# A change to a kernel

A Trainium2 kernel in Tile. Each change is traced through the code before it is run; then its result is given, and at the end why.

## The inputs

The reference program's inputs, by name, type and shape:

~~~text
L0_attn_x: float32 [2, 1024, 512]
L0_attn_ln_gamma: float32 [512]
L0_attn_ln_beta: float32 [512]
L0_attn_W_in: float32 [512, 8]
L0_attn_b_in: float32 [8]
L0_attn_decay_logit: float32 [8]
L0_attn_W_out: float32 [8, 512]
L0_attn_b_out: float32 [512]
L0_attn_D_skip: float32 [512]
L0_attn_W_down: float32 [512, 8]
L0_attn_b_down: float32 [8]
L0_attn_W_up: float32 [8, 512]
L0_attn_b_up: float32 [512]
L0_ffn_W1: float32 [2048, 512]
L0_ffn_W2: float32 [512, 2048]
L0_ffn_W3: float32 [2048, 512]
L1_attn_W_qkv: float32 [1536, 512]
L1_attn_b_qkv: float32 [1536]
L1_attn_W_out: float32 [512, 512]
L1_attn_b_out: float32 [512]
L1_ffn_w_gate: float32 [512, 2048]
L1_ffn_w_up: float32 [512, 2048]
L1_ffn_w_down: float32 [2048, 512]
~~~

## The kernel

This version passes the check below.

~~~python
import math
from contextlib import ExitStack
import concourse.bass as bass
import concourse.tile as tile
from concourse import mybir
from concourse.masks import make_identity
from concourse._compat import with_exitstack
F32 = mybir.dt.float32
BF16 = mybir.dt.bfloat16
AF = mybir.ActivationFunctionType
ALU = mybir.AluOpType
PSUM = bass.MemoryType.PSUM
P = 128
B, S, D = 2, 1024, 512
N = B * S
TT = 512
NTT = N // TT
NJ = TT // P
KC = D // P
HID = 2048
G = 4
GW = HID // G
NC = HID // P
R = 8
NH, HD = 16, 32
HG = NH * HD // P
QT = S // P
EPS = 1e-5
MASKED = -1e30
@with_exitstack
def two_layers(ctx: ExitStack, tc: tile.TileContext, t: dict, out: bass.AP):
    nc = tc.nc
    cst = ctx.enter_context(tc.tile_pool(name="cst", bufs=1))
    res = ctx.enter_context(tc.tile_pool(name="res", bufs=1))
    wp = ctx.enter_context(tc.tile_pool(name="wp", bufs=1))
    sm = ctx.enter_context(tc.tile_pool(name="sm", bufs=3))
    ps = ctx.enter_context(tc.tile_pool(name="ps", bufs=2, space=PSUM))
    def ps_wide(name):
        return ps.tile([P, 2, 512], F32, tag="wide", name=name, bufs=3)
    def ps_out(name):
        return ps.tile([P, 512], F32, tag="out", name=name, bufs=2)
    def ps_tr(name):
        return ps.tile([P, 4, P], F32, tag="wide", name=name, bufs=3)
    x1 = [res.tile([P, NJ, D], F32, tag=f"x1_{i}", name=f"x1_{i}") for i in range(NTT)]
    def load_x(i):
        nc.sync.dma_start(
            out=x1[i], in_=t["x"][i * TT : (i + 1) * TT, :].rearrange("(j p) d -> p j d", p=P)
        )
    def load_cols(w, g, tag, pool=wp):
        sb = pool.tile([P, KC, GW], F32, tag=tag, name=f"{tag}_{w}_{g}", bufs=1)
        nc.sync.dma_start(
            out=sb,
            in_=t[w][:, g * GW : (g + 1) * GW].rearrange("(k p) h -> p k h", p=P),
        )
        return sb
    load_x(0)
    w1 = {0: load_cols("W1T", 0, "wA")}
    w3 = {0: load_cols("W3T", 0, "wB")}
    load_x(1)
    ident = cst.tile([P, P], F32, name="ident")
    make_identity(nc, ident)
    mhalf = cst.tile([P, 4], F32, name="mhalf")
    nc.gpsimd.memset(mhalf, -0.5)
    bqk = cst.tile([P, 2 * HG], F32, name="bqk")
    nc.scalar.dma_start(out=bqk, in_=t["bqk"])
    def rstd_of(mv, n, name):
        ve = sm.tile([P, 4], F32, tag="ve", name=f"ve_{name}")
        nc.vector.tensor_scalar_add(ve[:, :n], mv[:, :n, 1], EPS)
        rs = sm.tile([P, 4], F32, tag="rs", name=f"rs_{name}")
        nc.gpsimd.tensor_tensor(rs[:, :n], ve[:, :n], mhalf[:, :n], ALU.pow)
        return rs
    def normalize(dst, src, n, name):
        st = sm.tile([P, 4, 6], F32, tag="st", name=f"st_{name}")
        mv = sm.tile([P, 4, 2], F32, tag="mv", name=f"mv_{name}")
        for j in range(n):
            nc.vector.bn_stats(st[:, j, :], src[:, j, :])
            nc.vector.bn_aggr(mv[:, j, :], st[:, j, :])
        rs = rstd_of(mv, n, name)
        for j in range(n):
            nc.vector.tensor_scalar(
                dst[:, j, :], src[:, j, :], mv[:, j, 0:1], rs[:, j : j + 1],
                ALU.subtract, ALU.mult,
            )
    def transpose_rows(dst, src, n, j0, name):
        for j in range(n):
            pt = ps_tr(f"pt_{name}_{j}")
            for k in range(KC):
                nc.tensor.transpose(pt[:, k, :], src[:, j, k * P : (k + 1) * P], ident)
            d = dst[:, :, (j0 + j) * P : (j0 + j + 1) * P]
            if j % 2:
                nc.scalar.copy(d, pt)
            else:
                nc.vector.tensor_copy(d, pt)
    def gate_up(h, wa, wb, xt, c, name):
        gu = ps_wide(f"gu_{name}_{c}")
        for half, w in ((0, wa), (1, wb)):
            for k in range(KC):
                nc.tensor.matmul(
                    gu[:, half, :], w[:, k, c * P : (c + 1) * P], xt[:, k, :],
                    start=(k == 0), stop=(k == KC - 1),
                )
        nc.scalar.activation(h[:, c, :], gu[:, 0, :], AF.Silu)
        nc.vector.tensor_mul(h[:, c, :], h[:, c, :], gu[:, 1, :])
    def down(h, wd, i, name, store=False):
        for j in range(NJ):
            po = ps_out(f"po_{name}_{j}")
            for c in range(4):
                nc.tensor.matmul(
                    po, h[:, c, j * P : (j + 1) * P], wd[c],
                    start=(c == 0), stop=(c == 3),
                )
            nc.vector.tensor_add(x1[i][:, j, :], x1[i][:, j, :], po)
            if store:
                r = i * TT + j * P
                nc.sync.dma_start(out=out[r : r + P, :], in_=x1[i][:, j, :])
    xt = {}
    with tc.tile_pool(name="a", bufs=1) as a:
        def bcast(name, pool=a):
            sb = pool.tile([P, D], F32, name=f"{name}_bc")
            nc.scalar.dma_start(out=sb, in_=t[name].partition_broadcast(P))
            return sb
        def per_row(name):
            sb = a.tile([R, 1], F32, name=f"{name}_sb")
            nc.scalar.dma_start(out=sb, in_=t[name])
            return sb
        def thin(name):
            sb = a.tile([P, KC, R], F32, name=f"{name}_sb")
            nc.scalar.dma_start(out=sb, in_=t[name])
            return sb
        def with_bias(w, b):
            sb = a.tile([R + 1, D], F32, name=f"{w}_aug")
            nc.scalar.dma_start(out=sb[:R, :], in_=t[w])
            nc.scalar.dma_start(out=sb[R : R + 1, :], in_=t[b])
            return sb
        gamma, beta, dskip = bcast("gamma"), bcast("beta"), bcast("dskip")
        w_in, w_down = thin("W_in"), thin("W_down")
        b_in, b_down, dlogit = per_row("b_in"), per_row("b_down"), per_row("decay")
        wo_aug, wup_aug = with_bias("W_out", "b_out"), with_bias("W_up", "b_up")
        decay = a.tile([R, 1], F32, name="decay_sig")
        nc.scalar.activation(decay, dlogit, AF.Sigmoid)
        had = ident
        step = 1
        while step < P:
            nxt = a.tile([P, P], F32, tag="had", name=f"had{step}", bufs=2)
            v0 = had.rearrange("p (n two h) -> p n two h", two=2, h=step)
            v1 = nxt.rearrange("p (n two h) -> p n two h", two=2, h=step)
            nc.vector.tensor_add(v1[:, :, 0, :], v0[:, :, 0, :], v0[:, :, 1, :])
            nc.vector.tensor_sub(v1[:, :, 1, :], v0[:, :, 0, :], v0[:, :, 1, :])
            had = nxt
            step *= 2
        w2h = res.tile([P, NC, D], F32, tag="big", name="w2h")
        def fwht_w2(q):
            cols = slice(q * P, (q + 1) * P)
            raw = a.tile([P, NC, P], F32, tag="hid", name=f"w2raw_{q}", bufs=2)
            nc.scalar.dma_start(
                out=raw, in_=t["W2T"][:, cols].rearrange("(c p) d -> p c d", p=P)
            )
            bufs = [
                a.tile([P, NC, P], F32, tag=tag, name=f"w2{tag}_{q}") for tag in ("xp", "y")
            ]
            for k in range(2):
                pw = ps_wide(f"pw_{q}_{k}")
                for m in range(2):
                    c = 8 * k + 4 * m
                    nc.tensor.matmul(
                        pw[:, m, :], had, raw[:, c : c + 4, :], start=True, stop=True
                    )
                nc.scalar.activation(
                    bufs[0][:, 8 * k : 8 * k + 8, :].rearrange("p c d -> p (c d)"),
                    pw.rearrange("p m d -> p (m d)"), AF.Copy, scale=1.0 / math.sqrt(HID),
                )
            src = bufs[0]
            for n, step in enumerate((1, 2, 4, 8)):
                dst = w2h[:, :, cols] if n == 3 else bufs[(n + 1) % 2]
                v0 = src.rearrange("p (n two h) d -> p n two h d", two=2, h=step)
                v1 = dst.rearrange("p (n two h) d -> p n two h d", two=2, h=step)
                nc.vector.tensor_add(v1[:, :, 0], v0[:, :, 0], v0[:, :, 1])
                nc.vector.tensor_sub(v1[:, :, 1], v0[:, :, 0], v0[:, :, 1])
                src = dst
        xn = {}
        def ln_in(i):
            xn[i] = a.tile([P, NJ, D], F32, tag="xn", name=f"xn_{i}", bufs=2)
            normalize(xn[i], x1[i], NJ, f"a{i}")
            xt[i] = res.tile([P, KC, TT], F32, tag=f"xt_{i}", name=f"xt0_{i}")
            transpose_rows(xt[i], xn[i], NJ, 0, f"a{i}")
        def affine(v):
            nc.gpsimd.tensor_mul(v, v, gamma.unsqueeze(1).to_broadcast([P, NJ, D]))
            nc.gpsimd.tensor_add(v, v, beta.unsqueeze(1).to_broadcast([P, NJ, D]))
        def rank8(w, src, name):
            srct = a.tile([P, KC, TT], F32, tag="srct", name=f"srct_{name}")
            transpose_rows(srct, src, NJ, 0, name)
            pu = ps_tr(f"pu_{name}").rearrange("p k c -> p (k c)")
            for k in range(KC):
                nc.tensor.matmul(
                    pu[:R, :], w[:, k, :], srct[:, k, :], start=(k == 0), stop=(k == KC - 1)
                )
            return pu
        def expand(y, ht, w, name):
            for j in range(NJ):
                pe = ps_tr(f"pe_{name}_{j}").rearrange("p k c -> p (k c)")
                nc.tensor.matmul(pe, ht[:, j * P : (j + 1) * P], w, start=True, stop=True)
                nc.vector.tensor_add(y[:, j, :], y[:, j, :], pe)
        scan = {}
        def branch(i):
            xp = a.tile([P, NJ, D], F32, tag="xp", name=f"xp_{i}")
            normalize(xp, xn[i], NJ, f"b{i}")
            affine(xp)
            pu = rank8(w_in, xp, f"u{i}")
            u = a.tile([R, TT], F32, tag="u", name=f"u_{i}")
            nc.scalar.activation(u, pu[:R, :], AF.Identity, bias=b_in)
            ht = a.tile([R + 1, TT], F32, tag="ht", name=f"ht_{i}", bufs=2)
            nc.gpsimd.memset(ht, 1.0)
            first = (i * TT) % S == 0
            nc.vector.tensor_tensor_scan(
                ht[:R, :], decay.to_broadcast([R, TT]), u,
                0.0 if first else scan[i - 1][:R, TT - 1 : TT], ALU.mult, ALU.add,
            )
            scan[i] = ht
            y = a.tile([P, NJ, D], F32, tag="y", name=f"y_{i}")
            nc.gpsimd.tensor_mul(y, xp, dskip.unsqueeze(1).to_broadcast([P, NJ, D]))
            nc.gpsimd.tensor_add(y, y, xn[i])
            expand(y, ht, wo_aug, f"o{i}")
            yp = a.tile([P, NJ, D], F32, tag="xp", name=f"yp_{i}")
            normalize(yp, y, NJ, f"c{i}")
            affine(yp)
            pf = rank8(w_down, yp, f"f{i}")
            hf = a.tile([R + 1, TT], F32, tag="hf", name=f"hf_{i}")
            nc.gpsimd.memset(hf, 1.0)
            nc.scalar.activation(hf[:R, :], pf[:R, :], AF.Relu, bias=b_down)
            expand(y, hf, wup_aug, f"p{i}")
            nc.gpsimd.tensor_add(x1[i], x1[i], y)
        def hidden(g, i):
            h = a.tile([P, 4, TT], F32, tag="hid", name=f"h0_{g}_{i}", bufs=2)
            for c in range(4):
                gate_up(h, w1[g], w3[g], xt[i], c, f"a{g}_{i}")
            return h
        ln_in(0)
        ln_in(1)
        for q in range(4):
            fwht_w2(q)
        load_x(2)
        load_x(3)
        waiting = None
        for g in range(G):
            if g + 1 < G:
                pool = wp if g % 2 else a
                w1[g + 1] = load_cols("W1T", g + 1, "wA", pool)
                w3[g + 1] = load_cols("W3T", g + 1, "wB", pool)
            for i in range(NTT):
                h = hidden(g, i)
                if waiting is not None:
                    wh, wg, wi = waiting
                    down(wh, [w2h[:, 4 * wg + c, :] for c in range(4)], wi, f"a{wg}_{wi}")
                waiting = (h, g, i)
                if g == 0:
                    branch(i)
                    if i + 2 < NTT:
                        ln_in(i + 2)
        wh, wg, wi = waiting
        down(wh, [w2h[:, 4 * wg + c, :] for c in range(4)], wi, f"a{wg}_{wi}")
    wg1 = {0: load_cols("gate", 0, "wA")}
    wu1 = {0: load_cols("up", 0, "wB")}
    with tc.tile_pool(name="b", bufs=1, reuse_waits="tile") as b:
        wqk = {}
        def load_qk(hg):
            wqk[hg] = b.tile([P, KC, 2, P], F32, tag="wqk", name=f"wqk_{hg}", bufs=2)
            for m in range(2):
                nc.sync.dma_start(
                    out=wqk[hg][:, :, m, :],
                    in_=t["WqkvT"][:, m * D + hg * P : m * D + (hg + 1) * P].rearrange(
                        "(k p) c -> p k c", p=P
                    ),
                )
        load_qk(0)
        load_qk(1)
        wv = b.tile([P, KC, D], F32, tag="wvo", name="wv")
        nc.sync.dma_start(
            out=wv, in_=t["WqkvT"][:, 2 * D :].rearrange("(k p) c -> p k c", p=P)
        )
        bv = b.tile([P, HG], F32, name="bv_col")
        nc.scalar.dma_start(out=bv, in_=t["bv"])
        bo = b.tile([P, D], F32, name="bo_bc")
        nc.scalar.dma_start(out=bo, in_=t["bo"].partition_broadcast(P))
        wout = None
        mask = b.tile([P, P], F32, name="mask")
        nc.gpsimd.memset(mask, 0.0)
        nc.gpsimd.affine_select(
            out=mask, in_=mask, compare_op=ALU.is_ge, fill=MASKED,
            base=0, pattern=[[-1, P]], channel_multiplier=1,
        )
        identb = b.tile([P, P], BF16, name="identb")
        nc.vector.tensor_copy(identb, ident)
        onesb = b.tile([P, P], BF16, name="onesb")
        nc.gpsimd.memset(onesb, 1.0)
        ones = b.tile([P, HD], F32, name="ones")
        nc.gpsimd.memset(ones, 1.0)
        parts3 = [b.tile([P, QT, 4, HD], BF16, name=f"parts_{i}") for i in range(2)]
        for z in parts3:
            nc.gpsimd.memset(z, 0.0)
        for i in range(NTT):
            xt[i] = res.tile([P, KC, TT], F32, tag=f"xt_{i}", name=f"xt1_{i}")
            for m in range(2):
                z = b.tile([P, 2, D], F32, tag="pt", name=f"z_{i}_{m}", bufs=4)
                normalize(z, x1[i][:, 2 * m : 2 * m + 2, :], 2, f"d{i}_{m}")
                transpose_rows(xt[i], z, 2, 2 * m, f"d{i}_{m}")
            nc.gpsimd.tensor_add(x1[i], x1[i], bo.unsqueeze(1).to_broadcast([P, NJ, D]))
        att = res.tile([P, HG, N], F32, tag="big", name="att")
        units = [(bb, hg) for bb in range(B) for hg in range(HG)]
        qk, vals = {}, {}
        def project(u, m):
            bb, hg = units[u]
            sb = b.tile([P, S], F32, tag=f"qk{m}", name=f"qk{m}_{u}", bufs=3)
            pq = ps_wide(f"pq_{u}_{m}")
            for n in range(2):
                for k in range(KC):
                    nc.tensor.matmul(
                        pq[:, n, :], wqk[hg][:, k, m, :], xt[2 * bb + n][:, k, :],
                        start=(k == 0), stop=(k == KC - 1),
                    )
            nc.scalar.activation(
                sb, pq.rearrange("p n c -> p (n c)"), AF.Identity,
                bias=bqk[:, m * HG + hg : m * HG + hg + 1],
            )
            qk[u, m] = sb
        def values(bb, n, half):
            if half == 0:
                vals[bb, n] = b.tile([P, NJ, D], F32, tag="v", name=f"v_{bb}_{n}", bufs=3)
            pv = ps_wide(f"pv_{bb}_{n}_{half}")
            for j in range(2):
                c = (2 * half + j) * P
                for k in range(KC):
                    nc.tensor.matmul(
                        pv[:, j, :], xt[2 * bb + n][:, k, c : c + P], wv[:, k, :],
                        start=(k == 0), stop=(k == KC - 1),
                    )
            nc.scalar.copy(vals[bb, n][:, 2 * half : 2 * half + 2, :], pv)
        tops, negs = {}, {}
        def maxima(u, qt, c):
            q, k = qk[u, 0], qk[u, 1]
            if qt == 0:
                tops[u] = sm.tile([P, 2, QT, 4], F32, tag="tops", name=f"tops_{u}", bufs=2)
            e = min((qt + 1) * P - c * 512, 512)
            pair = [ps_wide(f"m_{u}_{qt}_{c}_{p}") for p in range(2)]
            for h in range(4):
                rows = slice(h * HD, (h + 1) * HD)
                nc.tensor.matmul(
                    pair[h // 2][:, h % 2, :e], q[rows, qt * P : (qt + 1) * P],
                    k[rows, c * 512 : c * 512 + e], start=True, stop=True,
                )
            for p in range(2):
                if c == qt // 4:
                    d = pair[p][:, :, e - P : e]
                    nc.vector.tensor_add(d, d, mask.unsqueeze(1).to_broadcast([P, 2, P]))
                nc.vector.tensor_reduce(
                    out=tops[u][:, c, qt, 2 * p : 2 * p + 2], in_=pair[p][:, :, :e],
                    axis=mybir.AxisListType.X, op=ALU.max,
                )
        def shifts(u):
            top = tops.pop(u)
            nc.vector.tensor_tensor(
                top[:, 0, QT // 2 :], top[:, 0, QT // 2 :], top[:, 1, QT // 2 :], ALU.max
            )
            z = parts3[u % 2]
            rest = sm.tile([P, 2, QT, 4], F32, tag="rest", name=f"rest_{u}", bufs=2)
            nc.vector.tensor_scalar_mul(z[:, :, :, 0], top[:, 0], -1.0)
            nc.vector.scalar_tensor_tensor(
                rest[:, 0], top[:, 0], -1.0, z[:, :, :, 0], ALU.mult, ALU.subtract
            )
            nc.vector.tensor_copy(z[:, :, :, 1], rest[:, 0])
            nc.vector.tensor_sub(rest[:, 1], rest[:, 0], z[:, :, :, 1])
            nc.vector.tensor_copy(z[:, :, :, 2], rest[:, 1])
            px = ps.tile([P, QT, P], BF16, tag="wide", name=f"px_{u}", bufs=3)
            for qt in range(QT):
                nc.tensor.transpose(
                    px[:, qt, :], z[:, qt].rearrange("p h e -> p (h e)"), identb
                )
            negs[u] = b.tile([P, S], BF16, tag="neg", name=f"neg_{u}", bufs=2)
            nc.vector.tensor_copy(negs[u], px.rearrange("p t c -> p (t c)"))
        def weights(u, j, kt):
            q, k, neg = qk[u, 0], qk[u, 1], negs[u]
            name = f"{u}_{j}_{kt}"
            s = max(0, kt - 4 * j) * P
            cols = slice(j * 512 + s, (j + 1) * 512)
            pair = [ps_wide(f"s_{name}_{p}") for p in range(2)]
            for h in range(4):
                rows = slice(h * HD, (h + 1) * HD)
                nc.tensor.matmul(
                    pair[h // 2][:, h % 2, s:], k[rows, kt * P : (kt + 1) * P], q[rows, cols],
                    start=True, stop=False,
                )
            for h in range(4):
                rows = slice(h * HD, h * HD + 3)
                nc.tensor.matmul(
                    pair[h // 2][:, h % 2, s:], onesb[rows, :], neg[rows, cols],
                    start=False, stop=True,
                )
            got = []
            for p in range(2):
                pt = b.tile([P, 2, 512], F32, tag="pt", name=f"pt_{name}_{p}", bufs=4)
                nc.scalar.activation(
                    pt[:, :, s:], pair[p][:, :, s:], AF.Exp, scale=1.0 / math.sqrt(HD)
                )
                if kt >= 4 * j:
                    d = pt[:, :, s : s + P]
                    nc.gpsimd.affine_select(
                        out=d, in_=d, compare_op=ALU.is_ge, fill=0.0,
                        base=0, pattern=[[0, 2], [1, P]], channel_multiplier=-1,
                    )
                got.append(pt)
            return u, j, kt, s, got
        held = {}
        def gather(u, j, kt, s, pts):
            bb, hg = units[u]
            if kt == 0:
                held[u, j] = ps_out(f"o_{u}_{j}"), ps_out(f"w_{u}_{j}")
            po, pw = held[u, j]
            last = kt == 4 * j + 3
            v = vals[bb, kt // NJ][:, kt % NJ, hg * P : (hg + 1) * P]
            for dst, w in ((po, None), (pw, ones)):
                for h in range(4):
                    rows = slice(h * HD, (h + 1) * HD)
                    nc.tensor.matmul(
                        dst[rows, s:], v[:, rows] if w is None else w,
                        pts[h // 2][:, h % 2, s:], start=(kt == 0), stop=last,
                        tile_position=(0, h * HD),
                    )
            if last:
                inv = b.tile([P, 512], F32, tag="inv", name=f"inv_{u}_{j}")
                nc.vector.reciprocal(inv, pw)
                o = att[:, hg, bb * S + j * 512 : bb * S + (j + 1) * 512]
                nc.vector.tensor_mul(o, po, inv)
                nc.gpsimd.tensor_scalar_add(o, o, bv[:, hg : hg + 1])
        def load_out():
            nonlocal wout
            wout = b.tile([P, KC, D], F32, tag="wvo", name="wout")
            nc.sync.dma_start(out=wout, in_=t["WoutT"].rearrange("(k p) d -> p k d", p=P))
        def project_out(m):
            po = ps_wide(f"po_{m}")[:, 0, :]
            for k in range(KC):
                nc.tensor.matmul(
                    po, att[:, k, m * P : (m + 1) * P], wout[:, k, :],
                    start=(k == 0), stop=(k == KC - 1),
                )
            r = x1[m // NJ][:, m % NJ, :]
            nc.vector.tensor_add(r, r, po)
        first = [
            (u, qt, c) for u in range(len(units)) for qt in range(QT) for c in range(qt // 4 + 1)
        ]
        second = [
            (u, j, kt) for u in range(len(units)) for j in range(2) for kt in range(4 * j + 4)
        ]
        per, ahead = len(second) // len(units), 14
        between = {}
        for u in range(2, len(units)):
            between.setdefault(per * (u - 2) + 2, []).append((project, u, 0))
            between.setdefault(per * (u - 2) + 6, []).append((project, u, 1))
        for x in range(4):
            between.setdefault(per * 2 + 8 + 3 * x, []).append((values, 1, x // 2, x % 2))
        between.setdefault(per * 2 + 20, []).append((load_out,))
        for m in range(QT):
            between.setdefault(per * 4 + 6 + 4 * m, []).append((project_out, m))
        def do_first(n):
            u, qt, c = first[n]
            maxima(u, qt, c)
            if n + 1 == len(first) or first[n + 1][0] != u:
                shifts(u)
        for m in range(2):
            project(0, m)
        for x in range(4):
            values(0, x // 2, x % 2)
        for n in range(per):
            do_first(n)
            if n in (4, 8):
                project(1, n // 4 - 1)
        for n in range(per, ahead):
            do_first(n)
        behind = None
        for n, (u, j, kt) in enumerate(second):
            now = weights(u, j, kt)
            if behind is not None:
                gather(*behind)
            behind = now
            if n + ahead < len(first):
                do_first(n + ahead)
            for f, *args in between.pop(n, ()):
                if f is project and args[1] == 0:
                    load_qk(units[args[0]][1])
                f(*args)
        gather(*behind)
        for m in range(QT, N // P):
            project_out(m)
    with tc.tile_pool(name="c", bufs=2, reuse_waits="tile") as c_:
        wd_all = res.tile([P, G, 4, D], F32, tag="big", name="wd_all")
        wd = [wd_all[:, g] for g in range(G)]
        def load_down(g):
            nc.scalar.dma_start(
                out=wd[g],
                in_=t["down"][g * GW : (g + 1) * GW, :].rearrange("(p r) d -> p r d", r=4),
            )
        load_down(0)
        def sparse_hidden(g, i):
            name = f"c{g}_{i}"
            h = c_.tile([P, 4, TT], F32, tag="h", name=f"h_{name}")
            for r in range(4):
                gate_up(h, wg1[g], wu1[g], xt[i], r, name)
            ab = c_.tile([P, 4, TT], F32, tag="ab", name=f"ab_{name}")
            nc.scalar.activation(ab, h, AF.Abs)
            pair = ab.rearrange("p (q two) n -> p q two n", two=2)
            hi = c_.tile([P, 2, TT], F32, tag="hi", name=f"hi_{name}")
            lo = c_.tile([P, 2, TT], F32, tag="lo", name=f"lo_{name}")
            first = c_.tile([P, 4, TT], BF16, tag="first", name=f"first_{name}")
            win = first.rearrange("p (q two) n -> p q two n", two=2)
            nc.vector.tensor_tensor(hi, pair[:, :, 0], pair[:, :, 1], ALU.max)
            nc.vector.tensor_tensor(lo, pair[:, :, 0], pair[:, :, 1], ALU.min)
            nc.vector.tensor_tensor(win[:, :, 0], pair[:, :, 0], pair[:, :, 1], ALU.is_ge)
            nc.vector.tensor_tensor(win[:, :, 1], pair[:, :, 0], pair[:, :, 1], ALU.is_lt)
            both = c_.tile([P, 2, TT], BF16, tag="both", name=f"both_{name}")
            nc.vector.tensor_tensor(both[:, 0], lo[:, 0], hi[:, 1], ALU.is_ge)
            nc.vector.tensor_tensor(both[:, 1], lo[:, 1], hi[:, 0], ALU.is_gt)
            way = c_.tile([P, TT], BF16, tag="way", name=f"way_{name}")
            nc.vector.tensor_sub(way, both[:, 0], both[:, 1])
            wide = way.unsqueeze(1).to_broadcast([P, 2, TT])
            nc.vector.tensor_add(first[:, 0:2], first[:, 0:2], wide)
            nc.vector.tensor_sub(first[:, 2:4], first[:, 2:4], wide)
            nc.vector.scalar_tensor_tensor(h, first, 1.0, h, ALU.is_ge, ALU.mult)
            return h
        waiting = None
        for g in range(G):
            if g + 1 < G:
                load_down(g + 1)
            if g + 1 < G:
                pool = wp if g % 2 else c_
                wg1[g + 1] = load_cols("gate", g + 1, "wA", pool)
                wu1[g + 1] = load_cols("up", g + 1, "wB", pool)
            for i in range(NTT):
                h = sparse_hidden(g, i)
                if waiting is not None:
                    wh, wg, wi = waiting
                    down(wh, [wd[wg][:, r, :] for r in range(4)], wi, f"c{wg}_{wi}", wg == G - 1)
                waiting = (h, g, i)
        wh, wg, wi = waiting
        down(wh, [wd[wg][:, r, :] for r in range(4)], wi, f"c{wg}_{wi}", True)
def kernel(**inputs):
    import numpy as np
    import concourse.bacc as bacc
    from concourse.bass_utils import run_bass_kernel_spmd
    v = {name: np.asarray(a) for name, a in inputs.items()}
    def thin(w):
        return w.reshape(KC, P, R).transpose(1, 0, 2)
    def by_member(w):
        return w.reshape(D, G, P, 4).transpose(0, 1, 3, 2).reshape(D, HID)
    b_qkv = v["L1_attn_b_qkv"]
    given = {
        "x": v["L0_attn_x"].reshape(N, D),
        "gamma": v["L0_attn_ln_gamma"],
        "beta": v["L0_attn_ln_beta"],
        "dskip": v["L0_attn_D_skip"],
        "W_in": thin(v["L0_attn_W_in"]),
        "b_in": v["L0_attn_b_in"].reshape(R, 1),
        "decay": v["L0_attn_decay_logit"].reshape(R, 1),
        "W_out": v["L0_attn_W_out"],
        "b_out": v["L0_attn_b_out"].reshape(1, D),
        "W_down": thin(v["L0_attn_W_down"]),
        "b_down": v["L0_attn_b_down"].reshape(R, 1),
        "W_up": v["L0_attn_W_up"],
        "b_up": v["L0_attn_b_up"].reshape(1, D),
        "W1T": v["L0_ffn_W1"].T,
        "W3T": v["L0_ffn_W3"].T,
        "W2T": v["L0_ffn_W2"].T,
        "WqkvT": v["L1_attn_W_qkv"].T,
        "bqk": b_qkv[: 2 * D].reshape(2 * HG, P).T,
        "bv": b_qkv[2 * D :].reshape(HG, P).T,
        "WoutT": v["L1_attn_W_out"].T,
        "bo": v["L1_attn_b_out"],
        "gate": by_member(v["L1_ffn_w_gate"]),
        "up": by_member(v["L1_ffn_w_up"]),
        "down": v["L1_ffn_w_down"],
    }
    nc = bacc.Bacc("TRN2", target_bir_lowering=False, num_devices=1)
    arrays, aps = {}, {}
    for name, a in given.items():
        a = np.ascontiguousarray(a)
        arrays[f"in_{name}"] = a
        aps[name] = nc.dram_tensor(
            f"in_{name}", a.shape, mybir.dt.from_np(a.dtype), kind="ExternalInput"
        ).ap()
    out = nc.dram_tensor("out_x", (N, D), F32, kind="ExternalOutput").ap()
    with tile.TileContext(nc) as tc:
        two_layers(tc, aps, out)
    r = run_bass_kernel_spmd(nc, [arrays], core_ids=[0])
    return r.results[0]["out_x"].reshape(B, S, D)
~~~

## The check

Each version is built for the chip and then run in the instruction-level simulator with its race detector on. The run must end, and the outputs must be finite and agree with the reference within bounds. A version can fail by a data race, a semaphore race, a deadlock, NaN or inf, wrong values, a read of memory that it has not written, or a refusal by the build. The simulator fills memory that was never written with NaN and refuses most reads of bytes that still belong to an earlier tile. Tile gives a tile its slot at its first write; tiles of one tag take their slots in the order in which the code first writes them, while other ready work may be reordered; a deadlock over slots is found when the kernel is built. The race detector takes semaphore waits and drains, with what follows from them, as order. Queue order serves between TensorE's matmuls and transposes, except in the row-tile case below; on another engine it does not order a compute instruction's write after an earlier compute instruction's read, whatever the distance. It also counts as data races, when nothing orders them, two engines on one PSUM bank and 32-partition quadrant, reads included; two matmuls from different row tiles of one tiling mode into one bank and quadrant; and two Pool instructions in which different Q7 cores both read or both write the same 16 partitions, the cores being counted from each operand's start partition. A wait on an engine's compute instruction covers its earlier compute instructions. Most reads of SBUF or PSUM bytes last written under another tensor's name are refused, padding included.

## Change 1, to the kernel above

~~~diff
--- before.py
+++ after.py
@@ -32,13 +32,12 @@
     nc = tc.nc
     cst = ctx.enter_context(tc.tile_pool(name="cst", bufs=1))
     res = ctx.enter_context(tc.tile_pool(name="res", bufs=1))
-    wp = ctx.enter_context(tc.tile_pool(name="wp", bufs=1))
     sm = ctx.enter_context(tc.tile_pool(name="sm", bufs=3))
     ps = ctx.enter_context(tc.tile_pool(name="ps", bufs=2, space=PSUM))
     def ps_wide(name):
         return ps.tile([P, 2, 512], F32, tag="wide", name=name, bufs=3)
-    def ps_out(name):
-        return ps.tile([P, 512], F32, tag="out", name=name, bufs=2)
+    def ps_bank(name, which):
+        return ps.tile([P, 512], F32, tag=f"bank{which}", name=name, bufs=1)
     def ps_tr(name):
         return ps.tile([P, 4, P], F32, tag="wide", name=name, bufs=3)
     x1 = [res.tile([P, NJ, D], F32, tag=f"x1_{i}", name=f"x1_{i}") for i in range(NTT)]
@@ -46,17 +45,14 @@
         nc.sync.dma_start(
             out=x1[i], in_=t["x"][i * TT : (i + 1) * TT, :].rearrange("(j p) d -> p j d", p=P)
         )
-    def load_cols(w, g, tag, pool=wp):
-        sb = pool.tile([P, KC, GW], F32, tag=tag, name=f"{tag}_{w}_{g}", bufs=1)
+    def load_cols(pool, w, g, tag):
+        sb = pool.tile([P, KC, GW], F32, tag=tag, name=f"{tag}_{w}_{g}", bufs=2)
         nc.sync.dma_start(
             out=sb,
             in_=t[w][:, g * GW : (g + 1) * GW].rearrange("(k p) h -> p k h", p=P),
         )
         return sb
     load_x(0)
-    w1 = {0: load_cols("W1T", 0, "wA")}
-    w3 = {0: load_cols("W3T", 0, "wB")}
-    load_x(1)
     ident = cst.tile([P, P], F32, name="ident")
     make_identity(nc, ident)
     mhalf = cst.tile([P, 4], F32, name="mhalf")
@@ -103,7 +99,7 @@
         nc.vector.tensor_mul(h[:, c, :], h[:, c, :], gu[:, 1, :])
     def down(h, wd, i, name, store=False):
         for j in range(NJ):
-            po = ps_out(f"po_{name}_{j}")
+            po = ps_bank(f"po_{name}_{j}", j % 2)
             for c in range(4):
                 nc.tensor.matmul(
                     po, h[:, c, j * P : (j + 1) * P], wd[c],
@@ -115,6 +111,9 @@
                 nc.sync.dma_start(out=out[r : r + P, :], in_=x1[i][:, j, :])
     xt = {}
     with tc.tile_pool(name="a", bufs=1) as a:
+        w1 = {0: load_cols(a, "W1T", 0, "wA")}
+        w3 = {0: load_cols(a, "W3T", 0, "wB")}
+        load_x(1)
         def bcast(name, pool=a):
             sb = pool.tile([P, D], F32, name=f"{name}_bc")
             nc.scalar.dma_start(out=sb, in_=t[name].partition_broadcast(P))
@@ -148,7 +147,7 @@
             nc.vector.tensor_sub(v1[:, :, 1, :], v0[:, :, 0, :], v0[:, :, 1, :])
             had = nxt
             step *= 2
-        w2h = res.tile([P, NC, D], F32, tag="big", name="w2h")
+        w2h = a.tile([P, NC, D], F32, name="w2h")
         def fwht_w2(q):
             cols = slice(q * P, (q + 1) * P)
             raw = a.tile([P, NC, P], F32, tag="hid", name=f"w2raw_{q}", bufs=2)
@@ -243,9 +242,8 @@
         waiting = None
         for g in range(G):
             if g + 1 < G:
-                pool = wp if g % 2 else a
-                w1[g + 1] = load_cols("W1T", g + 1, "wA", pool)
-                w3[g + 1] = load_cols("W3T", g + 1, "wB", pool)
+                w1[g + 1] = load_cols(a, "W1T", g + 1, "wA")
+                w3[g + 1] = load_cols(a, "W3T", g + 1, "wB")
             for i in range(NTT):
                 h = hidden(g, i)
                 if waiting is not None:
@@ -258,8 +256,6 @@
                         ln_in(i + 2)
         wh, wg, wi = waiting
         down(wh, [w2h[:, 4 * wg + c, :] for c in range(4)], wi, f"a{wg}_{wi}")
-    wg1 = {0: load_cols("gate", 0, "wA")}
-    wu1 = {0: load_cols("up", 0, "wB")}
     with tc.tile_pool(name="b", bufs=1, reuse_waits="tile") as b:
         wqk = {}
         def load_qk(hg):
@@ -277,8 +273,8 @@
         nc.sync.dma_start(
             out=wv, in_=t["WqkvT"][:, 2 * D :].rearrange("(k p) c -> p k c", p=P)
         )
-        bv = b.tile([P, HG], F32, name="bv_col")
-        nc.scalar.dma_start(out=bv, in_=t["bv"])
+        bv = b.tile([P, D], F32, name="bv_bc")
+        nc.scalar.dma_start(out=bv, in_=t["bv"].partition_broadcast(P))
         bo = b.tile([P, D], F32, name="bo_bc")
         nc.scalar.dma_start(out=bo, in_=t["bo"].partition_broadcast(P))
         wout = None
@@ -300,40 +296,37 @@
         for i in range(NTT):
             xt[i] = res.tile([P, KC, TT], F32, tag=f"xt_{i}", name=f"xt1_{i}")
             for m in range(2):
-                z = b.tile([P, 2, D], F32, tag="pt", name=f"z_{i}_{m}", bufs=4)
+                z = b.tile([P, 2, D], F32, tag="pt", name=f"z_{i}_{m}", bufs=5)
                 normalize(z, x1[i][:, 2 * m : 2 * m + 2, :], 2, f"d{i}_{m}")
                 transpose_rows(xt[i], z, 2, 2 * m, f"d{i}_{m}")
             nc.gpsimd.tensor_add(x1[i], x1[i], bo.unsqueeze(1).to_broadcast([P, NJ, D]))
-        att = res.tile([P, HG, N], F32, tag="big", name="att")
+        att = {}
         units = [(bb, hg) for bb in range(B) for hg in range(HG)]
         qk, vals = {}, {}
-        def project(u, m):
+        def project(u, m, n):
             bb, hg = units[u]
-            sb = b.tile([P, S], F32, tag=f"qk{m}", name=f"qk{m}_{u}", bufs=3)
-            pq = ps_wide(f"pq_{u}_{m}")
-            for n in range(2):
-                for k in range(KC):
-                    nc.tensor.matmul(
-                        pq[:, n, :], wqk[hg][:, k, m, :], xt[2 * bb + n][:, k, :],
-                        start=(k == 0), stop=(k == KC - 1),
-                    )
+            if n == 0:
+                qk[u, m] = b.tile([P, S], F32, tag=f"qk{m}", name=f"qk{m}_{u}", bufs=3)
+            pq = ps_bank(f"pq_{u}_{m}_{n}", 1)
+            for k in range(KC):
+                nc.tensor.matmul(
+                    pq, wqk[hg][:, k, m, :], xt[2 * bb + n][:, k, :],
+                    start=(k == 0), stop=(k == KC - 1),
+                )
             nc.scalar.activation(
-                sb, pq.rearrange("p n c -> p (n c)"), AF.Identity,
+                qk[u, m][:, n * TT : (n + 1) * TT], pq, AF.Identity,
                 bias=bqk[:, m * HG + hg : m * HG + hg + 1],
             )
-            qk[u, m] = sb
-        def values(bb, n, half):
-            if half == 0:
+        def values(bb, n, j):
+            if j == 0:
                 vals[bb, n] = b.tile([P, NJ, D], F32, tag="v", name=f"v_{bb}_{n}", bufs=3)
-            pv = ps_wide(f"pv_{bb}_{n}_{half}")
-            for j in range(2):
-                c = (2 * half + j) * P
-                for k in range(KC):
-                    nc.tensor.matmul(
-                        pv[:, j, :], xt[2 * bb + n][:, k, c : c + P], wv[:, k, :],
-                        start=(k == 0), stop=(k == KC - 1),
-                    )
-            nc.scalar.copy(vals[bb, n][:, 2 * half : 2 * half + 2, :], pv)
+            pv = ps_bank(f"pv_{bb}_{n}_{j}", 1)
+            for k in range(KC):
+                nc.tensor.matmul(
+                    pv, xt[2 * bb + n][:, k, j * P : (j + 1) * P], wv[:, k, :],
+                    start=(k == 0), stop=(k == KC - 1),
+                )
+            nc.vector.tensor_add(vals[bb, n][:, j, :], pv, bv)
         tops, negs = {}, {}
         def maxima(u, qt, c):
             q, k = qk[u, 0], qk[u, 1]
@@ -396,7 +389,10 @@
                 )
             got = []
             for p in range(2):
-                pt = b.tile([P, 2, 512], F32, tag="pt", name=f"pt_{name}_{p}", bufs=4)
+                if kt == 0:
+                    pt = b.tile([P, 2, 512], F32, tag=f"acc{p}", name=f"acc_{name}_{p}", bufs=2)
+                else:
+                    pt = b.tile([P, 2, 512], F32, tag="pt", name=f"pt_{name}_{p}", bufs=5)
                 nc.scalar.activation(
                     pt[:, :, s:], pair[p][:, :, s:], AF.Exp, scale=1.0 / math.sqrt(HD)
                 )
@@ -408,38 +404,58 @@
                     )
                 got.append(pt)
             return u, j, kt, s, got
-        held = {}
+        held, sums = {}, {}
         def gather(u, j, kt, s, pts):
             bb, hg = units[u]
             if kt == 0:
-                held[u, j] = ps_out(f"o_{u}_{j}"), ps_out(f"w_{u}_{j}")
-            po, pw = held[u, j]
+                held[u, j] = ps_bank(f"o_{u}_{j}", 0)
+                sums[u, j] = pts
+            po = held[u, j]
             last = kt == 4 * j + 3
             v = vals[bb, kt // NJ][:, kt % NJ, hg * P : (hg + 1) * P]
-            for dst, w in ((po, None), (pw, ones)):
-                for h in range(4):
-                    rows = slice(h * HD, (h + 1) * HD)
-                    nc.tensor.matmul(
-                        dst[rows, s:], v[:, rows] if w is None else w,
-                        pts[h // 2][:, h % 2, s:], start=(kt == 0), stop=last,
-                        tile_position=(0, h * HD),
+            for h in range(4):
+                rows = slice(h * HD, (h + 1) * HD)
+                nc.tensor.matmul(
+                    po[rows, s:], v[:, rows], pts[h // 2][:, h % 2, s:],
+                    start=(kt == 0), stop=last, tile_position=(0, h * HD),
+                )
+            if kt:
+                for acc, pt in zip(sums[u, j], pts):
+                    nc.gpsimd.tensor_add(acc[:, :, s:], acc[:, :, s:], pt[:, :, s:])
+            if last:
+                if hg == 0:
+                    att[bb, j] = b.tile(
+                        [P, HG, 512], F32, tag="att", name=f"att_{bb}_{j}", bufs=3
                     )
-            if last:
-                inv = b.tile([P, 512], F32, tag="inv", name=f"inv_{u}_{j}")
-                nc.vector.reciprocal(inv, pw)
-                o = att[:, hg, bb * S + j * 512 : bb * S + (j + 1) * 512]
-                nc.vector.tensor_mul(o, po, inv)
-                nc.gpsimd.tensor_scalar_add(o, o, bv[:, hg : hg + 1])
+                nc.scalar.copy(att[bb, j][:, hg, :], po)
+        inv = {}
+        def total(u, j):
+            pw = ps_bank(f"w_{u}_{j}", 1)
+            for h in range(4):
+                rows = slice(h * HD, (h + 1) * HD)
+                nc.tensor.matmul(
+                    pw[rows, :], ones, sums[u, j][h // 2][:, h % 2, :],
+                    start=True, stop=True, tile_position=(0, h * HD),
+                )
+            inv[u, j] = b.tile([P, 512], F32, tag="inv", name=f"inv_{u}_{j}", bufs=1)
+            nc.scalar.copy(inv[u, j], pw)
+        def divide(u, j, q):
+            bb, hg = units[u]
+            r = inv[u, j][:, q * P : (q + 1) * P]
+            nc.vector.reciprocal(r, r)
+            if q == 3:
+                o = att[bb, j][:, hg, :]
+                nc.gpsimd.tensor_mul(o, o, inv[u, j])
         def load_out():
             nonlocal wout
             wout = b.tile([P, KC, D], F32, tag="wvo", name="wout")
             nc.sync.dma_start(out=wout, in_=t["WoutT"].rearrange("(k p) d -> p k d", p=P))
         def project_out(m):
-            po = ps_wide(f"po_{m}")[:, 0, :]
+            po = ps_bank(f"po_{m}", 1)
             for k in range(KC):
                 nc.tensor.matmul(
-                    po, att[:, k, m * P : (m + 1) * P], wout[:, k, :],
-                    start=(k == 0), stop=(k == KC - 1),
+                    po, att[m // QT, m // NJ % 2][:, k, m % NJ * P : (m % NJ + 1) * P],
+                    wout[:, k, :], start=(k == 0), stop=(k == KC - 1),
                 )
             r = x1[m // NJ][:, m % NJ, :]
             nc.vector.tensor_add(r, r, po)
@@ -451,27 +467,35 @@
         ]
         per, ahead = len(second) // len(units), 14
         between = {}
+        def put(n, *what):
+            between.setdefault(n, []).append(what)
+        for n, (u, j, kt) in enumerate(second):
+            if kt == 4 * j + 3:
+                put(n + 3, total, u, j)
+                for q in range(4):
+                    put(n + 4 + q // 2, divide, u, j, q)
         for u in range(2, len(units)):
-            between.setdefault(per * (u - 2) + 2, []).append((project, u, 0))
-            between.setdefault(per * (u - 2) + 6, []).append((project, u, 1))
-        for x in range(4):
-            between.setdefault(per * 2 + 8 + 3 * x, []).append((values, 1, x // 2, x % 2))
-        between.setdefault(per * 2 + 20, []).append((load_out,))
+            put(per * (u - 2), load_qk, units[u][1])
+            for x in range(4):
+                put(per * (u - 2) + 2 + 2 * x, project, u, x // 2, x % 2)
+        for x in range(8):
+            put(per * 2 + 3 + 2 * x, values, 1, x // 4, x % 4)
+        put(per * 2 + 20, load_out)
         for m in range(QT):
-            between.setdefault(per * 4 + 6 + 4 * m, []).append((project_out, m))
+            put(per * 4 + 2 * m + (m >= NJ), project_out, m)
         def do_first(n):
             u, qt, c = first[n]
             maxima(u, qt, c)
             if n + 1 == len(first) or first[n + 1][0] != u:
                 shifts(u)
-        for m in range(2):
-            project(0, m)
         for x in range(4):
-            values(0, x // 2, x % 2)
+            project(0, x // 2, x % 2)
+        for x in range(8):
+            values(0, x // 4, x % 4)
         for n in range(per):
             do_first(n)
-            if n in (4, 8):
-                project(1, n // 4 - 1)
+            if n % 3 == 2:
+                project(1, n // 6, n // 3 % 2)
         for n in range(per, ahead):
             do_first(n)
         behind = None
@@ -483,16 +507,19 @@
             if n + ahead < len(first):
                 do_first(n + ahead)
             for f, *args in between.pop(n, ()):
-                if f is project and args[1] == 0:
-                    load_qk(units[args[0]][1])
                 f(*args)
         gather(*behind)
+        for n in sorted(between):
+            for f, *args in between[n]:
+                f(*args)
         for m in range(QT, N // P):
             project_out(m)
     with tc.tile_pool(name="c", bufs=2, reuse_waits="tile") as c_:
-        wd_all = res.tile([P, G, 4, D], F32, tag="big", name="wd_all")
-        wd = [wd_all[:, g] for g in range(G)]
+        wg1 = {0: load_cols(c_, "gate", 0, "wA")}
+        wu1 = {0: load_cols(c_, "up", 0, "wB")}
+        wd = {}
         def load_down(g):
+            wd[g] = c_.tile([P, 4, D], F32, tag="wd", name=f"wd_{g}")
             nc.scalar.dma_start(
                 out=wd[g],
                 in_=t["down"][g * GW : (g + 1) * GW, :].rearrange("(p r) d -> p r d", r=4),
@@ -529,9 +556,8 @@
             if g + 1 < G:
                 load_down(g + 1)
             if g + 1 < G:
-                pool = wp if g % 2 else c_
-                wg1[g + 1] = load_cols("gate", g + 1, "wA", pool)
-                wu1[g + 1] = load_cols("up", g + 1, "wB", pool)
+                wg1[g + 1] = load_cols(c_, "gate", g + 1, "wA")
+                wu1[g + 1] = load_cols(c_, "up", g + 1, "wB")
             for i in range(NTT):
                 h = sparse_hidden(g, i)
                 if waiting is not None:
@@ -569,7 +595,7 @@
         "W2T": v["L0_ffn_W2"].T,
         "WqkvT": v["L1_attn_W_qkv"].T,
         "bqk": b_qkv[: 2 * D].reshape(2 * HG, P).T,
-        "bv": b_qkv[2 * D :].reshape(HG, P).T,
+        "bv": b_qkv[2 * D :],
         "WoutT": v["L1_attn_W_out"].T,
         "bo": v["L1_attn_b_out"],
         "gate": by_member(v["L1_ffn_w_gate"]),
~~~

### Trace

**Step 1. Hunks in order.**
- Pools: `wp` is dropped. `ps_out` (tag `out`, bufs 2) becomes `ps_bank` (tags `bank0` and `bank1`, bufs 1 each).
- `load_cols` takes a pool and uses bufs 2. The first loads move into pool `a`.
- `down`: `po` alternates between `bank0` and `bank1`.
- `w2h` moves from `res` into `a`. The early `gate`/`up` loads go.
- `bv` becomes a [P, 512] broadcast.
- `pt` has bufs 5. `att` becomes tiles of [P, 4, 512] with bufs 3.
- `project` is split by `n`, and `values` by `j`, each piece using `bank1`. The `bv` add moves into `values`.
- `weights`: kt 0 writes `acc0`/`acc1`, bufs 2 each.
- `gather`: GpSimd adds the exponentials into `acc`. `po` is in `bank0`.
- New `total` (`bank1`, then `inv`) and `divide`. `project_out` uses `bank1`.
- The schedule in `between` is rewritten, with a tail loop.
- Phase c: `wA`, `wB` and `wd` come from `c_`, two buffers each.

**Step 2. Space.** PSUM: `wide` is 3 × 2 banks and `bank0`/`bank1` add 2, so 8 of 8.

SBUF outside the phase pools: `res` 65536, `cst` 576, `sm` about 1600, so 67712 bytes. Pool `a` gains 16384 from `wA`/`wB` and 32768 from `w2h`. `wp` and the `big` tag of `res` lose the same amounts, so that phase is unchanged.

Pool `b`: wqk 8192, wvo 8192, bv and bo 4096, mask, identb, onesb and ones 1152, parts 4096, pt 20480, qk 24576, v 24576, neg 4096, acc 16384, att 24576, inv 2048. That is 142464, and with 67712 it is 210176. The Trainium skill's SBUF page leaves about 208 KiB usable. It fits by about 2,600.

Pool `c_` is about 112640 and has room.

**Step 3. Is the moved bias still right?** `nc.vector.tensor_add(vals[bb, n][:, j, :], pv, bv)` adds bv by feature column. The softmax weights sum to one after `divide`, so the sum carries bv exactly once. The new `"bv": b_qkv[2 * D :]` has the shape of `bo`. One PSUM input on VectorE is legal. The value is unchanged.

**Step 4. Are the new operands legal?** The GpSimd adds take `acc` and `pt`, and `tensor_mul(o, o, inv[u, j])` takes `att` and `inv`. All are SBUF. PSUM is read only by `nc.scalar.copy` and VectorE. At kt 0 s is 0 for both j, since `max(0, kt - 4 * j)` is 0, so `acc` is filled over all 512 columns before any partial add. No unwritten byte is read there.

**Step 5. The weight tags.** In `a`, `wA` holds g=0 and g=1. The g=2 load needs g=0 released, whose last readers are the `hidden(0, 3)` matmuls, already earlier in the code. The g=3 load repeats this. `wd` in `c_`: `load_down(2)` comes at g=1, when the `down` for (0,3) is still waiting in the code. That `down` runs after `sparse_hidden` of (1,0) and needs wd[0], its `h`, x1[3] and PSUM, so it can proceed, and the load waits for it.

**Step 6. The schedule in numbers.** `second` has 4 + 8 = 12 entries per unit, so `per` is 12. Unit 2 is n=24..35 (j=0 at 24..27, j=1 at 28..35), and unit 3 is n=36..47 (j=0 at 36..39, j=1 at 40..47). Units 0 to 3 are bb=0.

Tail n=12 of each kind: `put(n + 3, total, u, j)` gives total(2,0) at 30, total(2,1) at 38, total(3,0) at 42 and total(3,1) at 50. `put(per * 2 + 3 + 2 * x, values, 1, x // 4, x % 4)` gives vals[1,0] at 27, 29, 31, 33 and vals[1,1] at 35, 37, 39, 41.

**Step 7. First trips of the `v` tag.** It has bufs 3. Before the loop, vals[0,0] and vals[0,1] take two slots. At n=27 vals[1,0] takes the third. At n=35 `values(1, 1, 0)` needs a fourth.

Which one can go first? `v = vals[bb, kt // NJ]` reads vals[0,0] for kt 0..3 in every bb=0 unit, last in unit 3, j=1, n=40..43. vals[0,1] is read through n=47, and vals[1,0] serves units 4 onward. So the add into vals[1,1] must wait for the gathers of n=40..43, which stand later in the code.

Waiting alone is harmless if other work can pass it. The question is what is held meanwhile.

**Step 8. What the waiting add holds.** `pv = ps_bank(f"pv_{bb}_{n}_{j}", 1)` at n=35 has already been written by four matmuls. It occupies the only `bank1` slot until that add reads it. All later `bank1` tiles come after it in code order: pv(1,1,1) at 37, then total(2,1) and project(5,0,0) at 38. None can be first written before pv(1,1,0) is released.

**Step 9. Do the gathers of n=40..43 need `bank1`?** Gather n=40 reads acc(3,1), written by the exp in `weights(3, 1, 0)` under tags `acc0`/`acc1` with bufs 2. The tiles in order are (2,0) at 24, (2,1) at 28, (3,0) at 36 and (3,1) at 40.
- (3,0) reuses the slot of (2,0), whose last reader total(2,0) is at 30, ahead of the blocked pv. That closes.
- (3,1) needs (2,1) released. The last reader of (2,1) is `nc.tensor.matmul(pw[rows, :], ones, sums[u, j][h // 2]...)` in total(2,1) at 38, and `pw = ps_bank(f"w_{u}_{j}", 1)` is a `bank1` tile queued behind pv(1,1,0).

The cycle is: pv(1,1,0) holds bank1 → its add waits for vals[0,0] → gather(3,1,0) waits for acc(3,1) → acc(2,1) waits for total(2,1) → total(2,1) waits for bank1.

**Step 10. Can reordering break it?** Each edge is a slot or a data dependence. Within a tag the code's order of first writes stands, so total(2,1) cannot go before pv(1,1,0). Neither other `v` slot frees earlier than vals[0,0]. No alternative is left.

**Step 11. Remaining places.** `att` has bufs 3. att[1,1] is written after unit 4's j=1 at n=55, and att[0,0] is read by `project_out` 0..3 at 48..54, so this closes. `load_out` at 44 follows the last `values` at 41. `project_out(4)` at 57 follows divide(3,1) at 51..52. The row-tiled score matmuls still use separate banks of the `pair` tiles as in the printed unchanged lines.

**Step 12. Weighing.** Space, operands and values hold. The slot cycle over `bank1`, `v` and `acc` is closed on every schedule and is met while the kernel is being scheduled, before any simulation. The forecast is a deadlock found by the build.

Verdict before the run: it deadlocks (chance of passing: 4 in 100).

### Result

The version deadlocked.

~~~text
DeadlockException: Deadlock detected!
Tile wout_4232 (needed by I-4233, InstDMACopy from kernel.py::452) is waiting for a slot of tag 'wvo' of pool 'b' (bufs=1); all of that tag's slots are held by wv_2071.
Tile wqk_3_4860 (needed by I-4861, InstDMACopy from kernel.py::264) is waiting for a slot of tag 'wqk' of pool 'b' (bufs=2); all of that tag's slots are held by wqk_1_3922, wqk_2_4382.
Tile v_1_1_3882 (needed by I-3888, InstTensorTensor from kernel.py::329) is waiting for a slot of tag 'v' of pool 'b' (bufs=3); all of that tag's slots are held by v_0_0_2326, v_0_1_2351, v_1_0_3562.
Tile pv_1_1_1_3956 (needed by I-3957, InstMatmult from kernel.py::325) is waiting for a slot of tag 'bank1' of pool 'ps' (bufs=1); all of that tag's slots are held by pv_1_1_0_3883.
Tile acc_3_1_0_0_4056 (needed by I-4057, InstActivation from kernel.py::396) is waiting for a slot of tag 'acc0' of pool 'b' (bufs=2); all of that tag's slots are held by acc_2_1_0_0_3579, acc_3_0_0_0_3899.
Tile acc_3_1_0_1_4058 (needed by I-4059, InstActivation from kernel.py::396) is waiting for a slot of tag 'acc1' of pool 'b' (bufs=2); all of that tag's slots are held by acc_2_1_0_1_3581, acc_3_0_0_1_3902.
Tile m_4_6_1_0_4181 (needed by I-4183, InstMatmult from kernel.py::339) is waiting for a slot of tag 'wide' of pool 'ps' (bufs=3); all of that tag's slots are held by s_3_1_0_0_4046, s_3_1_0_1_4047, s_3_1_3_1_4162.
Tile pt_3_1_3_1_4173 (needed by I-4174, InstActivation from kernel.py::396) is waiting for a slot of tag 'pt' of pool 'b' (bufs=5); all of that tag's slots are held by pt_3_1_1_0_4094, pt_3_1_1_1_4096, pt_3_1_2_0_4129, pt_3_1_2_1_4131, pt_3_1_3_0_4171.
If the tiles on a line above must be live at the same time, raise bufs= for their tag or give some of them another tag.
  line 614, in kernel: with tile.TileContext(nc) as tc:
~~~

## Trying a fix

Steps 7 to 10 found it: v_1_1 waits for v_0_0 while pv_1_1_0 keeps bank1, so total(2,1) cannot release acc_2_1 for acc_3_1. Gather n=43, in trip 44, must precede values(1, 1, 0). A fourth v buffer needs 8192 bytes; Step 2 leaves about 2,600.

~~~diff
--- before.py
+++ after.py
@@ -480,6 +480,6 @@
                 put(per * (u - 2) + 2 + 2 * x, project, u, x // 2, x % 2)
         for x in range(8):
-            put(per * 2 + 3 + 2 * x, values, 1, x // 4, x % 4)
-        put(per * 2 + 20, load_out)
+            put(per * 2 + (3 + 2 * x if x < 4 else 16 + x), values, 1, x // 4, x % 4)
+        put(per * 2 + 23, load_out)
         for m in range(QT):
             put(per * 4 + 2 * m + (m >= NJ), project_out, m)
~~~

The second group of values moves to trips 44..47, after the last read of vals[0,0], and before gather n=56 first needs vals[1,1]. load_out follows at 47, before project_out(0) at 48. Every holder of v, bank1, acc, inv, att and wqk in phase b is then last used earlier in code than its successor's first write. Space is unchanged. Phase c's two wd buffers and races hidden by the deadlock remain the risk. Chance of passing: 85 in 100.

The patched version passed the check.

The run confirms that the reordered schedule builds, with values and races within the check; the patched version was not run on a chip. The patch cures the fault and undoes no part of the change. "must precede" is too strong: placing `values(1, 1, 0)` behind total(2,1), in trip 38, already opens the traced cycle. The later place also moves `load_out` from trip 44 to 47, with `project_out(0)` still at 48.

## Why change 1 failed

The rule comes from the message and the check: a tile waits until its tag has a free slot, and tiles of one tag are first written in code order. A wait for a reader that stands later in the code is harmless only while nothing that reader needs, directly or through other waits, is queued behind the waiting tile, or behind a tile that is held until the wait ends in a tag whose slots are all held meanwhile, as `pv` is here.

Before the change, `values` also came ahead of the gathers that free its `v` slot, but its `pv` sat in the three-slot `wide`. The sums went to `pw` in tag `out` inside `gather`, so no late `total` had to free an exponential tile (likely what kept these lines safe).

On a chip. The build stops while the instructions are being ordered, so no program exists and nothing reaches a chip.

The trace in hindsight. The forecast was right, and steps 7 to 10 decided it.

Step 11 is false where it says att[1,1] is written "after unit 4's j=1 at n=55". Unit 4 is n=48 to 59, its j=1 is 52 to 59, so `last` is met at n=59, and that gather is issued in trip 60. The att check still closes, since `project_out` 0 to 3 stand at 48, 50, 52, 54.

Step 4 is false where it says that PSUM is read only by `nc.scalar.copy` and VectorE: `nc.scalar.activation` also reads it, as in `project` and in the exp of `weights`. That is legal on ScalarE, so the step's conclusion stands.

The space total and the trips of the four totals in step 6 recount. The deadlock itself said nothing of values or races; the patched version then passed the check on both.

To carry over. When a change moves tiles to another tag, gives a tag fewer slots or reorders first writes, follow each holder's reader to the slot it needs itself, and check that releasing that slot does not need a later tile of a tag whose slots are all held meanwhile. Here that tag had one slot; the same can happen with more.
